# A change to a kernel

A Trainium2 kernel in raw Bass. Each change is traced through the code before it is run; then its result is given, and at the end why.

## The inputs

From the reference program:

~~~python
kernel_name = 'mk_vit_tower_d1_tok_img256_r4_ccaee5'
~~~

The reference program's inputs, by name, type and shape:

~~~text
x: float32 [4, 64, 56, 56]
L0_tok_w1: float32 [192, 64]
L0_tok_b1: float32 [192]
L0_tok_w2: float32 [64, 64]
L0_tok_b2: float32 [64]
L0_tok_pos_emb: float32 [7, 7]
L0_attn_Wq: float32 [64, 64]
L0_attn_Wk: float32 [64, 64]
L0_attn_Wv: float32 [64, 64]
L0_ffn_Wr: float32 [64, 8]
L0_ffn_br: float32 [8]
L0_ffn_W1: float32 [8, 64, 128]
L0_ffn_b1: float32 [8, 128]
L0_ffn_W2: float32 [8, 128, 64]
L0_ffn_b2: float32 [8, 64]
L0_ffn_gamma: float32 [64]
L0_ffn_beta: float32 [64]
~~~

## The kernel

This version passes the check below. Parts that the changes do not touch are left out, as marked.

~~~python
import math
import numpy as np
import concourse.bass as bass
from concourse import mybir
from contextlib import ExitStack
F32 = mybir.dt.float32
F16 = mybir.dt.float16
BF16 = mybir.dt.bfloat16
I32 = mybir.dt.int32
LOW = F16
ALU = mybir.AluOpType
ACT = mybir.ActivationFunctionType
AX = mybir.AxisListType
B, C, HT = 4, 64, 56
WS, NH = 4, 8
WT = WS * WS
# ... lines 17 to 19 left out
TILES = -(-NTOK // 128)
UT = 5
UPB = TILES // UT
UNITS = B * UPB
UP = UT * 4
UC = UP * WT
UTOK = UT * 128
HF = UTOK // 2
NE, NF = 8, 128
EPS = 1e-5
RW = HT + 2
RAWW = 6 + HT * RW + 2
KC = 512
NKC = 3
UPRIGHT = 12
# ... lines 35 to 41 stand in the diff
def constants():
    p = np.arange(128)
    c = np.zeros((128, C_END), np.float32)
    c[:, C_ID:C_ID + 128] = np.eye(128)
# ... lines 46 to 51 stand in the diff
    for t in range(TILES):
        for q in range(128):
            pair = 4 * t + q // 32
            if pair >= NPAIR:
                continue
            wi, wj = pair // (NW // 2), 2 * (pair % (NW // 2)) + q % 32 // 16
            qi, qj = q % WT // WS, q % WS
            for k in range(WT):
                ki, kj = k // WS, k % WS
                if (wi == NW - 1 and (qi >= half) != (ki >= half)) or (wj == NW - 1 and (qj >= half) != (kj >= half)):
                    edge[q, t, k] = -1e30
    c[:, C_EDGE:C_EDGE + TILES * WT] = edge.reshape(128, -1)
# ... lines 64 to 71 stand in the diff
        def sb(name, shape, dt=F32):
            return ctx.enter_context(nc.sbuf_tensor(name, shape, dt))
        def sem(name):
            return ctx.enter_context(nc.semaphore(name))
        two = ctx.enter_context(nc.psum_tensor("banks34", [128, 1024], F32))
        bank = [two[:, 512 * (i - 3):512 * (i - 3) + 512] if i in (3, 4) else ctx.enter_context(nc.psum_tensor(f"bank{i}", [128, 512], F32)) for i in range(8)]
        xw = sb("xw", [128, UNITS * UC])
        x3 = xw[:, :].rearrange("p (t c) -> p t c", c=C)
        h = sb("h", [128, B * TILES, C])
        xv = sb("xv", [128, B * TILES, C])
        xt = sb("xt", [128, B * TILES * 128], F16)
        cs = sb("cs", [128, C_END])
        id16 = sb("id16", [128, 128], F16)
        bias = sb("bias", [128, TILES, WT])
        wt = sb("wt", [128, W_END])
        posq = wt[:, W_POS:W_POS + WT]
        valid = sb("valid", [128, UT])
# ... lines 89 to 95 stand in the diff
        scr = sb("scr", [128, 22300])
        at = [0]
        def cut(n, dt=F32):
            words = n if dt in (F32, I32) else -(-n // 2)
            a = scr[:, at[0]:at[0] + words]
            at[0] += words
            assert at[0] <= 22300, at[0]
            return a if dt == F32 else a.bitcast(dt)
        raw = [cut(RAWW) for _ in range(2)]
        qb = [cut(UP * 32).rearrange("p (n q) -> p n q", q=32) for _ in range(2)]
# ... lines 106 to 114 stand in the diff
        ots = cut(384)
        xnu = cut(UTOK, F16).rearrange("p (t c) -> p t c", c=128)
        ln_s = sb("ln_s", [128, 8 * UT])
        ln_c = sb("ln_c", [128, UT * C])
        ln_q = sb("ln_q", [128, UT * C])
# ... lines 120 to 123 left out
        p32 = [cut(UTOK) for _ in range(NP)]
        qh = [cut(UTOK, F16) for _ in range(3)]
        ql = [cut(UTOK, F16) for _ in range(3)]
# ... lines 127 to 129 left out
        mxk = [cut(UT * (2 * NKC + 1)).rearrange("p (t k) -> p t k", k=2 * NKC + 1) for _ in range(2)]
        mq = cut(UT)
        zm = cut(UT * C, F16).rearrange("p (t c) -> p t c", c=C)
        xt3 = [cut(384) for _ in range(2)]
        hs = [[cut(UTOK) for _ in range(2)] for _ in range(2)]
        y1 = cut(UT * C)
        yo = [cut(UT * C).rearrange("p (t c) -> p t c", c=C) for _ in range(2)]
        y2 = [cut(UT * C) for _ in range(2)]
        w2f = ln_q[:, 0:C]
# ... lines 139 to 141 left out
        pick = [cut(128) for _ in range(NE)]
# ... lines 143 to 149 left out
        ln_c3 = [ln_c[:, :], cut(UT * C)]
# ... lines 151 to 155 left out
        an = sb("an", [128, 128])
# ... lines 157 to 162 left out
        ones = sb("ones", [128, 128])
        S = {n: sem(n) for n in (
# ... lines 165 to 168 left out
            "band_ordered",
# ... lines 170 to 172 left out
            "setup_done",
            "buffers_zeroed",
            "queries_projected",
            "keys_projected",
            "values_projected",
# ... lines 178 to 191 stand in the diff
            "win_out_picked",
            "win_out_transposed",
            "win_out_t_copied",
            "projection_ready",
            "residual_ready",
            "variance_ready",
            "root_ready",
            "tokens_normed",
            "tokens_transposed",
            "tokens_t_copied",
# ... lines 202 to 240 left out
        class Chain:
            def __init__(self, eng, name):
                self.eng, self.sem, self.n = eng, S[name], 0
            def __call__(self, ins, lag=0, meanwhile=None):
                self.n += 1
                ins.then_inc(self.sem, 1)
                if meanwhile:
# ... lines 248 to 253 stand in the diff
            return ap.to_broadcast(shape)
        def tk(ap, c=C):
            return ap.rearrange("p (t c) -> p t c", c=c)
        def unit_tiles(u):
            return slice(u * UT, u * UT + UT)
        PAIRS = UT * NKC
        def global_order():
# ... lines 261 to 264 left out
            for g, n in enumerate(per_group):
# ... lines 266 to 268 left out
            def pairs(n):
                got = []
                for _ in range(min(n, len(queue))):
# ... lines 272 to 276 left out
            work = [("Q", 0, 0), ("Q", 0, 1)] + [("M", 0, n) for n in range(PAIRS)] + [("L", 0, 0)]
            work += [("Q", 1, 0), ("Q", 1, 1), ("T", 0, 0), ("T", 0, 1)]
            for g in range(UNITS * GROUPS):
# ... lines 280 to 287 left out
                if r == 0 and j >= 1:
                    work += [("F", j - 1, 0)]
                work += [("V", j, GROUP * r + k) for k in range(GROUP)]
                work += pairs(per_group[g] - 1)
            return work + [("F", UNITS - 1, 0)]
# ... lines 293 to 296 left out
        def bank_order():
            free = {k: 0 for k in (0, 1, 2, 3, 5, 6, 7)}
            pe, reader, choice = 0, {"exp": 0, "max": 0}, {}
            for kind, i, n in global_work:
                if kind == "V":
                    pe += 526
                for part in range(WRITES[kind]):
# ... lines 304 to 310 left out
                    choice[kind, i, n, part] = k
            return choice
        bank_of = bank_order()
        job_of, njobs = {}, 0
        for kind, i, n in global_work:
# ... lines 316 to 322 stand in the diff
        def bands_needed(u):
            b, s_ = u // UPB, u % UPB
            return NW * b + min(NW, -(-UP * (s_ + 1) // (NW // 2)))
        def band_rows(u):
            s_ = u % UPB
            return list(range(8 * UT * s_ // NW, min(NW, 8 * UT * (s_ + 1) // NW)))
# ... lines 329 to 331 left out
        def out_bank(kind, i, n, part=0):
            return bank[bank_of[kind, i, n, part]]
# ... lines 334 to 341 left out
        def _(sp):
# ... lines 343 to 353 left out
            sp.dma_start(wt[:, :], wts).then_inc(S["win_weights_loaded"], 16)
# ... lines 355 to 363 left out
            for b in range(2, B):
                sp.wait_ge(S["band_ordered"], NW * (b - 1))
# ... lines 366 to 388 left out
        def _(g):
            ch = Chain(g, "gpsimd_chain")
            for b in range(B):
                ch(g.memset(xw[:, b * UPB * UC + NPAIR * WT:(b + 1) * UPB * UC], 0.0))
            ch(g.memset(ones[:, :], 1.0))
            ch(g.memset(nhalf[:, :], -0.5))
            ch(g.memset(valid[:, :], 1.0))
            ch(g.memset(valid[64:128, UT - 1:UT], 0.0))
            ch(g.memset(xv[:, :, 63:64], 1.0))
            ch(g.memset(xv.rearrange("p (b t) c -> p b t c", b=B)[64:128, :, TILES - 1, 63:64], 0.0))
            g.wait_ge(S["consts_loaded"], 16)
            g.tensor_copy(id16[:, :], ident).then_inc(S["setup_done"], 1)
            g.wait_ge(S["setup_done"], 1)
# ... lines 402 to 408 left out
            def order(b, wi):
                band = raw[b % 2][:, 6 + wi * WS * RW:6 + (wi + 1) * WS * RW].rearrange("p (i c) -> p i c", c=RW)
                src = band[:, :, 0:56].rearrange("p i (m q) -> p m i q", q=8)[:, :, :, 0:4]
                at0 = b * UPB * UC + wi * (NW // 2) * WT
                dst = xw[:, at0:at0 + (NW // 2) * WT].rearrange("p (m i q) -> p m i q", i=WS, q=WS)
                g.tensor_copy(dst, src).then_inc(S["band_ordered"], 1)
                g.wait_ge(S["band_ordered"], NW * b + wi + 1)
            def s_shift(u):
                g.wait_ge(S["scores_max_ready"], 2 * u + 2)
# ... lines 418 to 428 stand in the diff
                g.tensor_tensor(y, var, nhalf[:, :], ALU.pow).then_inc(S["root_ready"], 1)
            wrap(0, 0, HEAD_ROWS)
            for wi in range(NW):
                if wi == HEAD_ROWS // WS - 1:
                    wrap(0, HEAD_ROWS)
                order(0, wi)
                if wi == 5:
                    g.wait_ge(S["win_weights_loaded"], NW1)
                    g.tensor_tensor(bias[:, :, :], cs[:, C_EDGE:C_EDGE + TILES * WT].rearrange("p (t k) -> p t k", k=WT),
# ... lines 438 to 452 stand in the diff
                    if b < B:
                        if s_ == 0:
# ... lines 455 to 460 stand in the diff
                g.wait_ge(S["expert_input_ready"], i + 1)
                hu = h[:, unit_tiles(i), :]
                ch(g.tensor_tensor(hu, hu, bc(ber[:, :].rearrange("p (o c) -> p o c", o=1), [128, UT, C]), ALU.add))
            g.wait_ge(S["glob_weights_loaded"], NW2)
            for i in range(UNITS - 2):
                root(UNITS + i, ln_s[:, :])
                add_beta(i)
            root(2 * UNITS - 2, ln_s[:, :])
            add_beta(UNITS - 2)
            root(2 * UNITS - 1, ln_s[:, :])
            add_beta(UNITS - 1)
            def out_rest(u):
                g.wait_ge(S["out_normed"], u + 1)
                y3 = tk(y2[u % 2])
                ch(g.tensor_tensor(y3, y3, bc(gar[:, :].rearrange("p (o c) -> p o c", o=1), [128, UT, C]), ALU.mult))
                if u >= 2:
                    g.wait_ge(S[f"tokens_out{u % 2}"], 16 * (u // 2))
                g.tensor_tensor(yo[u % 2], y3, h[:, unit_tiles(u), :], ALU.add).then_inc(S["out_ready"], 1)
                g.wait_ge(S["out_ready"], u + 1)
            def add_second_bias(u):
                g.wait_ge(S["expert_input_transposed"], u + 1)
                g.wait_ge(S["second_weights_ready"], 2 * (u // UPB) + 2)
                x3u = x3[:, unit_tiles(u), :]
                g.tensor_tensor(x3u, x3u, bc(b2s[:, u // UPB, :].rearrange("p (o c) -> p o c", o=1), [128, UT, C]), ALU.add).then_inc(S["residual_biased"], 1)
            add_second_bias(0)
            add_second_bias(1)
            for u in range(UNITS):
                root(2 * UNITS + u, ln_s3[u % 2])
# ... lines 489 to 494 left out
        def _(a):
            ch = Chain(a, "scalar_chain")
            a.dma_start(cs[:, :], cst).then_inc(S["consts_loaded"], 16)
# ... lines 498 to 500 left out
            def out_t_copy(u):
                a.wait_ge(S["win_out_transposed"], u + 1)
                if u >= 1:
                    a.wait_ge(S["projection_ready"], u)
                a.activation(ots, bank[7][:, 0:384], ACT.Copy).then_inc(S["win_out_t_copied"], 1)
            def place_queries(u):
                a.wait_ge(S["queries_projected"], u + 1)
                if u >= 2:
                    a.wait_ge(S["win_scores_ready"], u - 1)
                for hf in range(2):
                    r = slice(64 * hf, 64 * hf + 64)
                    a.activation(qb[u % 2][r, :, 16 * hf:16 * hf + 16], halves(bank[0][r, 0:UC]), ACT.Identity,
                                 bias=bqs[r, :], scale=float(1 / math.sqrt(C / NH))).then_inc(S["queries_placed"], 1)
            def probs_t_copy(u):
                a.wait_ge(S["probs_transposed"], u + 1)
                if u >= 1:
                    a.wait_ge(S["win_out_ready"], u)
                a.activation(pts.rearrange("p n (w k) -> p n w k", k=WT)[:, :, 0::2, :],
                             two[:, 0:UTOK].rearrange("p (n w k) -> p n w k", w=2, k=WT), ACT.Copy).then_inc(S["probs_t_copied"], 1)
            def bias_keys(u):
# ... lines 521 to 523 left out
                a.activation(kk, bank[1][:, 0:UC], ACT.Identity, bias=bkc).then_inc(S["keys_biased"], 1)
            def win_exp(u):
                a.wait_ge(S["scores_shifted"], u + 1)
                if u >= 1:
                    a.wait_ge(S["probs_transposed"], u)
                a.activation(pn, s1, ACT.Exp).then_inc(S["win_exp_ready"], 1)
# ... lines 530 to 540 stand in the diff
                    a.wait_ge(S["win_out_ready"], u - 1)
                for q in range(4):
# ... lines 543 to 552 stand in the diff
            a.wait_ge(S["product_part_ready"], 3)
            a.wait_ge(S["window_phase_done"], 1)
            def q_high(i, hf):
                if i >= 3 and hf == 0:
                    a.wait_ge(S["energies_ready"], 2 * TILES * (i - 2))
                a.wait_ge(S["job_computed"], job_of["Q", i, hf, 0] + 1)
                a.activation(qh[i % 3][:, HF * hf:HF * hf + HF], out_bank("Q", i, hf)[:, 0:HF], ACT.Copy).then_inc(S["query_high"], 1)
            def unnorm(i):
# ... lines 561 to 563 left out
                for hf in range(2):
                    r = slice(64 * hf, 64 * hf + 64)
                    a.activation(un[r, HF * hf:HF * hf + HF], bank[4][r, 0:HF], ACT.Copy).then_inc(S["sums_copied"], 1)
            def exponentials(i, k):
# ... lines 568 to 572 left out
                for hf in range(2):
                    a.wait_ge(S["energies_ready"], 2 * g + hf + 1)
                    a.activation(p32[g % NP][:, HF * hf:HF * hf + HF], out_bank("E", i, k, hf)[:, 0:HF], ACT.Exp, scale=sc[:, 1:2]).then_inc(S["exp_ready"], 1)
            for kind, i, n in global_work:
                if kind == "Q":
                    q_high(i, n)
                elif kind == "E":
                    exponentials(i, n)
            unnorm(UNITS - 1)
            def pick_expert(n, e0, e1):
                for e in range(e0, e1):
# ... lines 584 to 586 left out
                    a.activation(pick[e], ident, ACT.Copy, scale=cf[:, m:m + 1]).then_inc(S["diagonal_ready"], 1)
# ... lines 588 to 593 left out
            for u in range(UNITS):
# ... lines 595 to 597 left out
                a.activation(xt3[u % 2], bank[0][:, 0:384], ACT.Copy).then_inc(S["expert_input_t_copied"], 1)
# ... lines 599 to 616 left out
                a.dma_start(dst, src).then_inc(S["out_stored"], 16)
        @block.tensor
        def _(t):
            t.wait_ge(S["win_weights_loaded"], NW1)
# ... lines 621 to 627 stand in the diff
            def queries(u):
                if u >= 3:
# ... lines 630 to 647 stand in the diff
                    t.wait_ge(S["values_placed"], 4 * u)
                for j in range(4):
                    for q in range(4):
                        at = C_REP + 32 * j
                        l = t.matmul(bank[3 + j // 2][32 * q:32 * q + 32, j % 2 * 160:j % 2 * 160 + 160].rearrange("p (n c) -> p n c", c=16),
                                     cs[:, at:at + 32], v2.rearrange("p (n c) -> p n c", c=C)[:, :, 16 * q:16 * q + 16], start=True, stop=True)
                l.then_inc(S["values_repeated"], 1)
            def scores(u):
# ... lines 656 to 669 stand in the diff
                l.then_inc(S["probs_transposed"], 1)
            def weighted_values(u):
                t.wait_ge(S["probs_t_copied"], u + 1)
                t.wait_ge(S["values_placed"], 4 * u + 4)
                t.wait_ge(S["queries_placed"], 2 * min(u + 3, UNITS))
                if u >= 1:
                    t.wait_ge(S["win_out_picked"], u)
                for p in range(UP):
# ... lines 678 to 690 stand in the diff
            def project(u):
                t.wait_ge(S["win_out_t_copied"], u + 1)
                for j in range(3):
                    l = t.matmul(bank[7][:, 128 * j:128 * j + 128], ots[:, 128 * j:128 * j + 128], w2b, start=True, stop=True)
# ... lines 695 to 701 stand in the diff
                    dst = bank[2][:, :].bitcast(F16)[:, i * 128:i * 128 + 128]
                    if u % UPB * UT + i < UPRIGHT:
                        l = t.transpose(dst, xnu[:, i, :], id16[:, :])
                    else:
                        t.transpose(dst[0:64], xnu[:, i, 64:128], id16[:, :])
# ... lines 707 to 714 stand in the diff
            t.wait_ge(S["glob_weights_centred"], 3)
            t.wait_ge(S["tokens_t_copied"], UNITS)
            t.matmul(bank[2][:, 0:128], wq2[:, :], wk2[:, :], start=True, stop=True).then_inc(S["glob_products_ready"], 1)
            t.transpose(bank[3][:, 0:64], wv2[:, :], cs[0:64, C_ID:C_ID + 64]).then_inc(S["glob_products_ready"], 1)
            t.wait_ge(S["product_part_ready"], 3)
            t.wait_ge(S["window_phase_done"], 1)
            t.wait_ge(S["tokens_t_copied"], UNITS)
            last_exp, last_use = {}, {}
            def freed(kind, i, n, part=0):
                k = bank_of[kind, i, n, part]
# ... lines 725 to 728 left out
                last_exp[k], last_use[k] = (2 * (i * TILES + n) + part + 1, 0) if kind == "E" else (0, job_of[kind, i, n, part] + 1)
# ... lines 730 to 736 left out
            def q_max(i, n):
                tt, kc = n // NKC, n % NKC
# ... lines 739 to 741 left out
                for side in range(2):
                    r = slice(64 * side, 64 * side + 64)
                    c0 = (i // UPB * TILES + UPRIGHT * side) * 128 + kc * KC
                    t.matmul(pair[side][:, 0:KC], qh[i % 3][r, tt * 128:tt * 128 + 128], xt[r, c0:c0 + KC], start=True, stop=True).then_inc(S["job_computed"], 1)
# ... lines 746 to 751 left out
            def max_rows(i, hf):
                t.wait_ge(S["maxima_ready"], i + 1)
                bk_ = freed("T", i, hf)
                for c0 in (0, 128, 256):
                    lo = hf * HF + c0
                    n = min(128, HF - c0)
                    while n > 0:
                        tt, p0 = lo // 128, lo % 128
# ... lines 760 to 820 left out
            t.matmul(bank[6][0:B, 32:32 + NE], ones[0:B, 0:B], rt[0:B, 0:NE], start=True, stop=True).then_inc(S["router_step_tensor"], 1)
            keep_warm(bank[2], 36)
            t.wait_ge(S["router_step_vector"], 3)
            t.matmul(bank[6][:, 64:64 + 4 * B * NE], ones[0:B, :], cf[0:B, :], start=True, stop=True).then_inc(S["router_step_tensor"], 1)
# ... lines 825 to 878 left out
        def _(v_):
            v = v_
            ch = Chain(v, "vector_chain")
            NORM = 6
            def norm_stage(n, j, src, dst, masked, signal=None, meanwhile=None):
                s, m, q, var, y = (ln_s[:, k * UT:(k + 1) * UT] for k in range(5))
                c3, q3 = tk(ln_c[:, :]), tk(ln_q[:, :])
                if j == 0:
                    ch(v.tensor_reduce(s, src, AX.X, ALU.add), 0, meanwhile)
                    ch(v.tensor_scalar(m, s, 1.0 / C, None, ALU.mult), 0, meanwhile)
                elif j == 1:
                    ch(v.tensor_tensor(c3, src, bc(m.rearrange("p (t o) -> p t o", o=1), [128, UT, C]), ALU.subtract), 0, meanwhile)
                elif j == 2:
                    ch(v.tensor_tensor(q3, c3, c3, ALU.mult), 0, meanwhile)
                elif j == 3:
                    ch(v.tensor_reduce(q, q3, AX.X, ALU.add), 0, meanwhile)
                elif j == 4:
                    v.tensor_scalar(var, q, 1.0 / C, EPS, ALU.mult, ALU.add).then_inc(S["variance_ready"], 1)
                else:
                    v.wait_ge(S["root_ready"], n + 1)
                    if masked:
                        ch(v.tensor_tensor(y, y, valid[:, :], ALU.mult))
                    n = dst.shape[-1]
                    l = v.tensor_tensor(dst, c3[:, :, 0:n], bc(y.rearrange("p (t o) -> p t o", o=1), [128, UT, n]), ALU.mult)
                    if signal is None:
                        ch(l)
                    else:
                        l.then_inc(signal, 1)
            def split(src, dst, n):
                ch(v.tensor_copy(dst[:, :, 0:n], src[:, :, 0:n]))
                return v.tensor_tensor(dst[:, :, C:C + n], src[:, :, 0:n], dst[:, :, 0:n], ALU.subtract)
            ch(v.memset(o, 0.0))
            ch(v.memset(pts, 0.0))
            ch(v.memset(v2, 0.0))
            ch(v.memset(xnu[:, :, :], 1.0))
# ... lines 914 to 926 stand in the diff
                for i, n in ((0, 4), (1, 1)):
                    dst = s1[:, 512 * i:512 * i + 128 * n].rearrange("p (t h k) -> p t h k", h=NH, k=WT)
                    src = bank[5 + i][:, 0:128 * n].rearrange("p (t h k) -> p t h k", h=NH, k=WT)
# ... lines 930 to 948 stand in the diff
                v.tensor_reduce(mx, s1.rearrange("p (n k) -> p n k", k=WT), AX.X, ALU.max).then_inc(S["scores_max_ready"], 1)
            def residual(u):
                v.wait_ge(S["projection_ready"], u + 1)
# ... lines 952 to 1002 stand in the diff
                    l = v.tensor_scalar(wgt[:, 64 * hf:64 * hf + 64], wgt[:, 64 * hf:64 * hf + 64], wgt[:, 63:64], None, ALU.subtract)
                    if hf:
                        ch(l)
# ... lines 1006 to 1008 left out
            ch(v.tensor_tensor(wvx[:, 64:66], cs[:, C_ID + 63:C_ID + 65], cs[:, C_ID + 127:C_ID + 129], ALU.add))
            ch(v.tensor_copy(an[:, :], bank[2][:, 0:128]))
            v.tensor_reduce(sc[:, 0:1], an[:, :], AX.X, ALU.max, apply_absolute_value=True).then_inc(S["product_max_ready"], 1)
            v.wait_ge(S["product_max_ready"], 2)
            ch(v.tensor_scalar(sc[:, 1:2], sc[:, 1:2], 1e-30, None, ALU.max))
            ch(v.reciprocal(sc[:, 2:3], sc[:, 1:2]))
            ch(v.tensor_scalar(an[:, :], an[:, :], sc[:, 2:3], None, ALU.mult))
            for j in range(3):
                v.tensor_copy(a3[:, j, :], an[:, :]).then_inc(S["product_part_ready"], 1)
                if j < 2:
                    v.wait_ge(S["product_part_ready"], j + 1)
                    ch(v.tensor_tensor(an[:, :], an[:, :], a3[:, j, :], ALU.subtract))
            v.wait_ge(S["tokens_t_copied"], UNITS)
            v.wait_ge(S["win_out_ready"], UNITS)
# ... lines 1023 to 1025 left out
            def q_low(i, hf):
                v.wait_ge(S["query_high"], 2 * i + hf + 1)
                c = slice(HF * hf, HF * hf + HF)
                v.tensor_tensor(ql[i % 3][:, c], out_bank("Q", i, hf)[:, 0:HF], qh[i % 3][:, c], ALU.subtract).then_inc(S["job_used"], 1)
            def k_max(i, n, side):
# ... lines 1031 to 1034 left out
                v.tensor_reduce(mxk[i % 2][:, n // NKC, k:k + 1], out_bank("M", i, n, side)[:, 0:KC], AX.X, ALU.max).then_inc(S["job_used"], 1)
# ... lines 1036 to 1039 left out
            def q_shift(i, n):
                v.wait_ge(S["job_computed"], job_of["T", i, n, 0] + 1)
                c = slice(HF * n, HF * n + HF)
                v.tensor_tensor(qh[i % 3][32:64, c], out_bank("T", i, n)[32:64, 0:HF], qh[i % 3][32:64, c], ALU.add).then_inc(S["job_used"], 1)
            def top(i):
# ... lines 1045 to 1048 left out
                v.tensor_scalar(zm[:, :, 63:64], mq.rearrange("p (t o) -> p t o", o=1), -1.0, None, ALU.mult).then_inc(S["maxima_ready"], 1)
            def close(i):
# ... lines 1051 to 1058 left out
                hu = h[:, unit_tiles(i), :]
# ... lines 1060 to 1089 left out
            v.tensor_scalar(acc3t[0:64, :], bank[4][0:64, 384:384 + B], 1.0 / NTOK, None, ALU.mult).then_inc(S["router_step_vector"], 1)
# ... lines 1091 to 1093 left out
            def softmax(src, dst, k):
                ch(v.tensor_reduce(R(2, 1), src, AX.X, ALU.max))
                v.tensor_scalar(R(3), src, R(2, 1), None, ALU.subtract).then_inc(S["logits_shifted"], 1)
# ... lines 1097 to 1115 left out
            v.tensor_scalar(R(17, 2), R(10)[:, 0:2], R(10)[:, 0:1], None, ALU.subtract).then_inc(S["logits_shifted"], 1)
# ... lines 1117 to 1137 left out
            for e in range(NE):
                v.tensor_scalar(pick1[e], ident, cf[:, NE + e:NE + e + 1], None, ALU.mult).then_inc(S["diagonal_ready_vector"], 1)
# ... lines 1140 to 1144 left out
            def choose(n):
# ... lines 1146 to 1154 left out
                v.tensor_scalar(w2s[:, n, :], w2p, gt, None, ALU.mult).then_inc(S["second_weights_ready"], 1)
            choose(0)
            choose(1)
            def norm_tail(u):
                y = ln_s3[u % 2][:, 4 * UT:5 * UT]
                v.wait_ge(S["root_ready"], 2 * UNITS + u + 1)
# ... lines 1161 to 1164 left out
            for u in range(UNITS):
# ... lines 1166 to 1175 left out
                c3, q3 = tk(ln_c3[u % 2]), tk(ln_q[:, :])
                ch(v.tensor_reduce(s, y3, AX.X, ALU.add))
                ch(v.tensor_scalar(m, s, 1.0 / C, None, ALU.mult))
                ch(v.tensor_tensor(c3, y3, bc(m.rearrange("p (t o) -> p t o", o=1), [128, UT, C]), ALU.subtract))
                ch(v.tensor_tensor(q3, c3, c3, ALU.mult))
                if u >= 1:
                    norm_tail(u - 1)
                ch(v.tensor_reduce(q, q3, AX.X, ALU.add))
                v.tensor_scalar(var, q, 1.0 / C, EPS, ALU.mult, ALU.add).then_inc(S["variance_ready"], 1)
            norm_tail(UNITS - 1)
_W = ["x", "wts", "Wq", "Wk", "Wv", "Wr", "br", "W1", "b1_t", "W2", "fb2", "gamma", "beta", "cst"]
def kernel(**i):
    import concourse.bacc as bacc
    from concourse.bass_utils import run_bass_kernel_spmd as run
    a = {k: np.asarray(v) for k, v in i.items()}
    w1 = a["L0_tok_w1"].reshape(C, 3, C)
    b1 = a["L0_tok_b1"].reshape(C, 3)
    he = np.arange(C).reshape(C // NH, NH).T.reshape(-1)
    wts = np.zeros((128, W_END), a["x"].dtype)
    for hf in range(2):
        r = slice(64 * hf, 64 * hf + 64)
        for c, m in ((W_Q, w1[:, 0]), (W_K, w1[:, 1]), (W_O, a["L0_tok_w2"])):
            wts[r, c + 64 * hf:c + 64 * hf + 64] = m.T
        wts[r, W_BQ], wts[r, W_BK] = b1[:, 0], b1[:, 1]
# ... lines 1200 to 1206 stand in the diff
    given = {
        "x": a["x"], "wts": wts, "Wq": a["L0_attn_Wq"], "Wk": a["L0_attn_Wk"], "Wv": a["L0_attn_Wv"],
        "Wr": a["L0_ffn_Wr"], "br": a["L0_ffn_br"].reshape(1, NE), "W1": a["L0_ffn_W1"], "b1_t": a["L0_ffn_b1"].T, "W2": a["L0_ffn_W2"],
        "fb2": a["L0_ffn_b2"], "gamma": a["L0_ffn_gamma"].reshape(1, C), "beta": a["L0_ffn_beta"].reshape(1, C), "cst": constants(),
# ... lines 1211 to 1213 left out
    for name in _W:
        arrays[f"in_{name}"] = np.ascontiguousarray(given[name])
# ... lines 1216 to 1221 left out
~~~

## The check

Each version is built for the chip and then run in the instruction-level simulator with its race detector on. The run must end, and the outputs must be finite and agree with the reference within bounds. A version can fail by a data race, a semaphore race, a deadlock, NaN or inf, wrong values, a read of memory that it has not written, or a refusal by the build. The simulator fills memory that was never written with NaN and refuses most reads of bytes that still belong to an earlier tile.

## Change 1, to the kernel above

~~~diff
--- before.py
+++ after.py
@@ -35,7 +35,7 @@
 REST = NTOK - 128 * UPRIGHT - KC * NKC
 CAPACITY = float(math.ceil(B * NTOK * 1.25 / NE))
 HEAD_ROWS = 20
-C_ID, C_REP, C_HEAD, C_EDGE = 0, 128, 256, 264
+C_ID, C_REP, C_HEAD, C_BLOCK, C_EDGE = 0, 128, 256, 264, 272
 C_RANK = C_EDGE + TILES * WT
 C_DIAG = C_RANK + NE
 C_END = C_DIAG + B
@@ -46,6 +46,7 @@
     m = np.arange(32)
     for j in range(4):
         c[:, C_REP + 32 * j:C_REP + 32 * j + 32] = (p[:, None] // 64 == m[None] // WT) & (p[:, None] % 64 // WT == j) & (p[:, None] % WT == m[None] % WT)
+    c[:, C_BLOCK:C_BLOCK + NH] = p[:, None] // WT == np.arange(NH)[None]
     c[:, C_HEAD:C_HEAD + NH] = p[:, None] % NH == np.arange(NH)[None]
     half = WS // 2
     edge = np.zeros((128, TILES, WT), np.float32)
@@ -64,8 +65,8 @@
     c[:, C_RANK:C_RANK + NE] = NE - np.arange(NE)[None]
     c[:, C_DIAG:C_DIAG + B] = p[:, None] == np.arange(B)[None]
     return c
-W_Q, W_K, W_V, W_O, W_BV, W_B2, W_POS, W_BQ, W_BK = 0, 128, 256, 384, 512, 576, 640, 656, 657
-W_END = 658
+W_Q, W_K, W_V, W_O, W_BV, W_B2, W_POS, W_BQ, W_BK = 0, 128, 256, 384, 512, 513, 577, 593, 594
+W_END = 595
 def vit_tower(nc, x, wts, Wq, Wk, Wv, Wr, br, W1, b1_t, W2, fb2, gamma, beta, cst, out, tok):
     ctx = ExitStack()
     with ctx:
@@ -89,7 +90,7 @@
         nhalf = sb("nhalf", [128, UT])
         wqb, wkb, wvb, w2b = (wt[:, c:c + 128] for c in (W_Q, W_K, W_V, W_O))
         bqc, bkc = wt[:, W_BQ:W_BQ + 1], wt[:, W_BK:W_BK + 1]
-        bvr, b2r = wt[:, W_BV:W_BV + C], wt[:, W_B2:W_B2 + C]
+        bvc, b2r = wt[0:C, W_BV:W_BV + 1], wt[:, W_B2:W_B2 + C]
         bqs = sb("bqs", [128, 1])
         acc3 = sb("acc3", [128, B - 1, C])
         ident = cs[:, C_ID:C_ID + 128]
@@ -106,9 +107,9 @@
         km = cut(UP * 128).rearrange("p (n h k) -> p n h k", h=NH, k=WT)
         v2 = cut(2 * UC)
         kk = cut(UC)
-        vb = [cut(2 * UP * C).rearrange("p (n c) -> p n c", c=C) for _ in range(2)]
+        vb = [cut(2 * UP * (C + NH)).rearrange("p (n c) -> p n c", c=C + NH) for _ in range(2)]
         s1 = cut(UTOK)
-        mx, den, rden = (cut(UT * NH) for _ in range(3))
+        mx, rden = (cut(UT * NH) for _ in range(2))
         pn = cut(UTOK)
         pts = cut(UP * 3 * WT).rearrange("p (n k) -> p n k", k=3 * WT)
         o = cut(6 * C)
@@ -178,14 +179,17 @@
             "queries_placed",
             "keys_biased",
             "key_head_masked",
-            "values_biased",
+            "values_copied",
             "values_repeated",
+            "value_bias_ready",
+            "value_bias_projected",
+            "tokens_scaled",
+            "tokens_high",
             "values_placed",
             "win_scores_ready",
             "scores_max_ready",
             "scores_shifted",
             "win_exp_ready",
-            "win_probs_ready",
             "probs_transposed",
             "probs_t_copied",
             "win_out_ready",
@@ -248,6 +252,12 @@
                     meanwhile()
                 if self.n > lag:
                     self.eng.wait_ge(self.sem, self.n - lag)
+            def mark(self, ins):
+                self.n += 1
+                ins.then_inc(self.sem, 1)
+                return self.n
+            def done(self, n):
+                self.eng.wait_ge(self.sem, n)
         def halves(ap):
             return ap.rearrange("p (n q) -> p n q", q=WT)
         def bc(ap, shape):
@@ -316,7 +326,7 @@
             for part in range(0 if kind == "E" else WRITES[kind]):
                 job_of[kind, i, n, part] = njobs
                 njobs += 1
-        STAGES = 6
+        STAGES = 8
         def unit_of(it, stage):
             u = it - stage
             return u if 0 <= u < UNITS else None
@@ -418,11 +428,22 @@
                 s = s1.rearrange("p (n k) -> p n k", k=WT)
                 g.tensor_tensor(s, s, bc(mx.rearrange("p (n o) -> p n o", o=1), [128, UT * NH, WT]), ALU.subtract).then_inc(S["scores_shifted"], 1)
                 g.wait_ge(S["scores_shifted"], u + 1)
-            def p_norm(u):
-                g.wait_ge(S["win_exp_ready"], 2 * u + 2)
-                g.tensor_tensor(pn.rearrange("p (n k) -> p n k", k=WT), pn.rearrange("p (n k) -> p n k", k=WT),
-                                bc(rden.rearrange("p (n o) -> p n o", o=1), [128, UT * NH, WT]), ALU.mult).then_inc(S["win_probs_ready"], 1)
-                g.wait_ge(S["win_probs_ready"], u + 1)
+            def scale_tokens(u):
+                y = ln_s[:, 4 * UT:5 * UT]
+                g.wait_ge(S["root_ready"], u + 1)
+                if u % UPB == UPB - 1:
+                    ch(g.tensor_tensor(y, y, valid[:, :], ALU.mult))
+                xvu = xv[:, unit_tiles(u), 0:63]
+                g.tensor_tensor(xvu, tk(ln_c[:, :])[:, :, 0:63], bc(y.rearrange("p (t o) -> p t o", o=1), [128, UT, 63]), ALU.mult).then_inc(S["tokens_scaled"], 1)
+                if u >= 1:
+                    g.wait_ge(S["tokens_transposed"], u)
+                if u % UPB == UPB - 1:
+                    ch(g.tensor_copy(xnu[:, :, 63:128:64], bc(valid[:, :].rearrange("p (t o) -> p t o", o=1), [128, UT, 2])))
+                elif u % UPB == 0 and u:
+                    ch(g.tensor_copy(xnu[:, :, 63:128:64], ones[:, 0:2 * UT].rearrange("p (t o) -> p t o", o=2)))
+                g.wait_ge(S["tokens_scaled"], u + 1)
+                g.tensor_copy(xnu[:, :, 0:63], xvu).then_inc(S["tokens_high"], 1)
+                g.wait_ge(S["tokens_high"], u + 1)
             def root(n, stats):
                 var, y = (stats[:, k * UT:(k + 1) * UT] for k in (3, 4))
                 g.wait_ge(S["variance_ready"], n + 1)
@@ -438,15 +459,6 @@
                                     bc(posq.rearrange("p (o k) -> p o k", o=1), [128, TILES, WT]), ALU.add).then_inc(S["setup_done"], 1)
                     g.wait_ge(S["setup_done"], 2)
             for it in range(UNITS + STAGES):
-                u = unit_of(it, 5)
-                if u is not None:
-                    root(u, ln_s[:, :])
-                u = unit_of(it, 3)
-                if u is not None:
-                    p_norm(u)
-                u = unit_of(it, 2)
-                if u is not None:
-                    s_shift(u)
                 u = unit_of(it, 1)
                 if u is not None:
                     b, s_ = u // UPB + 1, u % UPB
@@ -455,6 +467,13 @@
                             wrap(b)
                         for wi in range(3 * s_, min(NW, 3 * s_ + 3)):
                             order(b, wi)
+                u = unit_of(it, 2)
+                if u is not None:
+                    s_shift(u)
+                u = unit_of(it, 5)
+                if u is not None:
+                    root(u, ln_s[:, :])
+                    scale_tokens(u)
             g.wait_ge(S["product_max_ready"], 1)
             g.partition_all_reduce(sc[:, 1:2], sc[:, 0:1], 128, bass.bass_isa.ReduceOp.max).then_inc(S["product_max_ready"], 1)
             def add_beta(i):
@@ -530,11 +549,6 @@
             def tokens_t_copy(u):
                 a.wait_ge(S["tokens_transposed"], u + 1)
                 a.activation(xt[:, u * UTOK:(u + 1) * UTOK], bank[2][:, :].bitcast(F16)[:, 0:UTOK], ACT.Copy).then_inc(S["tokens_t_copied"], 1)
-            def out_copy(u):
-                a.wait_ge(S["win_out_ready"], u + 1)
-                if u >= 1:
-                    a.wait_ge(S["win_out_transposed"], u)
-                a.activation(o[:, 0:UT * C], bank[0][:, 0:UT * C], ACT.Copy).then_inc(S["win_out_picked"], 1)
             def place_values(u):
                 a.wait_ge(S["values_repeated"], u + 1)
                 if u >= 2:
@@ -543,10 +557,20 @@
                     r = slice(32 * q, 32 * q + 32)
                     a.activation(vb[u % 2][r, :, 16 * q:16 * q + 16].rearrange("p (i n) c -> p i n c", i=2),
                                  two[r, :].rearrange("p (i n) -> p i n", i=2)[:, :, 0:UC].rearrange("p i (n c) -> p i n c", c=16), ACT.Copy).then_inc(S["values_placed"], 1)
+            def copy_values(u):
+                a.wait_ge(S["values_projected"], u + 1)
+                if u >= 1:
+                    a.wait_ge(S["values_repeated"], u)
+                for odd in range(2):
+                    r = slice(64 * odd, 64 * odd + 64)
+                    a.activation(v2[r].rearrange("p (n k c) -> p n k c", k=2, c=8)[:, :, odd, :],
+                                 bank[2][r, 0:UC].rearrange("p (n c) -> p n c", c=8), ACT.Copy).then_inc(S["values_copied"], 1)
             a.wait_ge(S["buffers_zeroed"], 1)
+            a.wait_ge(S["setup_done"], 1)
+            a.activation(an[0:C, :], ones[0:C, :], ACT.Copy, scale=bvc).then_inc(S["value_bias_ready"], 1)
             for it in range(UNITS + STAGES):
-                for stage, work in ((4, out_t_copy), (1, place_queries), (3, probs_t_copy), (1, bias_keys), (2, win_exp),
-                                    (5, tokens_t_copy), (3, out_copy), (1, place_values)):
+                for stage, work in ((3, win_exp), (7, tokens_t_copy), (1, bias_keys), (2, place_values), (1, copy_values),
+                                    (4, out_t_copy), (3, probs_t_copy), (1, place_queries)):
                     u = unit_of(it, stage)
                     if u is not None:
                         work(u)
@@ -621,7 +645,10 @@
             t.wait_ge(S["consts_loaded"], 16)
             t.wait_ge(S["setup_done"], 1)
             t.wait_ge(S["buffers_zeroed"], 1)
+            t.wait_ge(S["value_bias_ready"], 1)
+            t.matmul(bank[7][:, 0:C], an[0:C, :], w2b[0:C, 0:C], start=True, stop=True).then_inc(S["value_bias_projected"], 1)
             def keys(u):
+                t.wait_ge(S["band_ordered"], bands_needed(u))
                 if u >= 1:
                     t.wait_ge(S["keys_biased"], u)
                 t.matmul(bank[1][:, 0:UC], wkb, xw[:, u * UC:(u + 1) * UC], start=True, stop=True).then_inc(S["keys_projected"], 1)
@@ -630,18 +657,17 @@
                     t.wait_ge(S["win_out_picked"], u - 2)
                 t.matmul(bank[0][:, 0:UC], wqb, xw[:, u * UC:(u + 1) * UC], start=True, stop=True).then_inc(S["queries_projected"], 1)
             def values_of_unit(u):
-                t.wait_ge(S["band_ordered"], bands_needed(u))
-                if u >= 1:
-                    t.wait_ge(S["values_biased"], 2 * u)
-                if u >= 5:
-                    t.wait_ge(S["tokens_t_copied"], u - 4)
+                if u >= 1:
+                    t.wait_ge(S["values_copied"], 2 * u)
+                if u >= 6:
+                    t.wait_ge(S["tokens_t_copied"], u - 5)
                 for j in range(UT):
                     for odd in range(2):
                         l = t.matmul(bank[2][64 * odd:64 * odd + 64, C * j:C * j + C], xw[:, u * UC + 64 * j:u * UC + 64 * j + 64],
                                      wvb[:, C * odd:C * odd + C], start=True, stop=True)
                 l.then_inc(S["values_projected"], 1)
             def repeat_values(u):
-                t.wait_ge(S["values_biased"], 2 * u + 2)
+                t.wait_ge(S["values_copied"], 2 * u + 2)
                 if u >= 2:
                     t.wait_ge(S["probs_t_copied"], u - 1)
                 if u >= 1:
@@ -656,14 +682,16 @@
                 t.wait_ge(S["queries_placed"], 2 * u + 2)
                 t.wait_ge(S["key_head_masked"], 8 * u + 8)
                 if u >= 1:
-                    t.wait_ge(S["scores_max_ready"], 2 * u)
+                    t.wait_ge(S["scores_max_ready"], 2 * u - 1)
                 for p in range(UP):
                     tt, q = p // 4, p % 4
                     l = t.matmul(bank[5 + tt // 4][32 * q:32 * q + 32, tt % 4 * 128:tt % 4 * 128 + 128],
                                  qb[u % 2][:, p, :], km[:, p, :, :], start=True, stop=True)
                 l.then_inc(S["win_scores_ready"], 1)
             def probs_turn(u):
-                t.wait_ge(S["win_probs_ready"], u + 1)
+                t.wait_ge(S["win_exp_ready"], u + 1)
+                if u >= 1:
+                    t.wait_ge(S["probs_t_copied"], u)
                 t.wait_ge(S["values_placed"], 4 * min(u + 2, UNITS))
                 for i in range(UT):
                     l = t.transpose(bank[3 + i // 4][:, i % 4 * 128:i % 4 * 128 + 128], pn[:, i * 128:i * 128 + 128], ident)
@@ -678,13 +706,12 @@
                     tt, q = p // 4, p % 4
                     w0 = 10 * q + 2 * tt
                     for w in range(2):
-                        l = t.matmul(bank[0][32 * q:32 * q + 32, tt * C:tt * C + C], pts[:, p, WT * w:WT * w + 2 * WT], vb[u % 2][:, w0 + w, :],
+                        l = t.matmul(bank[0][32 * q:32 * q + 32, tt * (C + NH):(tt + 1) * (C + NH)], pts[:, p, WT * w:WT * w + 2 * WT], vb[u % 2][:, w0 + w, :],
                                      start=w == 0, stop=w == 1)
                 l.then_inc(S["win_out_ready"], 1)
             def out_turn(u):
                 t.wait_ge(S["win_out_picked"], u + 1)
-                if u >= 1:
-                    t.wait_ge(S["residual_ready"], u)
+                t.wait_ge(S["residual_ready"], u + 1)
                 for j in range(3):
                     l = t.transpose(bank[7][:, 128 * j:128 * j + 128], o[:, 128 * j:128 * j + 128], ident)
                 l.then_inc(S["win_out_transposed"], 1)
@@ -695,7 +722,7 @@
                 l.then_inc(S["projection_ready"], 1)
             def tokens_turn(u):
                 t.wait_ge(S["tokens_normed"], u + 1)
-                t.wait_ge(S["values_biased"], 2 * min(u + 5, UNITS))
+                t.wait_ge(S["values_copied"], 2 * min(u + 6, UNITS))
                 if u >= 1:
                     t.wait_ge(S["tokens_t_copied"], u)
                 for i in range(UT):
@@ -707,8 +734,8 @@
                         l = t.transpose(dst[64:128], xnu[:, i, 0:64], id16[:, :])
                 l.then_inc(S["tokens_transposed"], 1)
             for it in range(UNITS + STAGES):
-                for stage, work in ((1, keys), (1, queries), (3, probs_turn), (4, project), (5, tokens_turn), (3, weighted_values),
-                                    (1, repeat_values), (0, values_of_unit), (1, scores), (3, out_turn)):
+                for stage, work in ((4, out_turn), (1, queries), (3, probs_turn), (0, keys), (6, tokens_turn), (4, project),
+                                    (1, repeat_values), (3, weighted_values), (1, scores), (0, values_of_unit)):
                     u = unit_of(it, stage)
                     if u is not None:
                         work(u)
@@ -914,13 +941,20 @@
             for b_ in qb:
                 ch(v.memset(b_, 0.0))
             ch(v.memset(vb[0], 0.0))
-            v.memset(vb[1], 0.0).then_inc(S["buffers_zeroed"], 1)
+            ch(v.memset(vb[1], 0.0))
             v.wait_ge(S["consts_loaded"], 16)
+            for n, b_ in enumerate(vb):
+                l = v.tensor_copy(b_[:, :, C:C + NH], bc(cs[:, C_BLOCK:C_BLOCK + NH].rearrange("p (o h) -> p o h", o=1), [128, 2 * UP, NH]))
+                if n == 0:
+                    ch(l)
+            l.then_inc(S["buffers_zeroed"], 1)
             v.wait_ge(S["win_weights_loaded"], NW1)
+            v.wait_ge(S["value_bias_projected"], 1)
+            v.tensor_tensor(b2r, bank[7][:, 0:C], b2r, ALU.add).then_inc(S["residual_ready"], 1)
             def biased_scores(u):
                 v.wait_ge(S["win_scores_ready"], u + 1)
                 if u >= 1:
-                    v.wait_ge(S["win_exp_ready"], 2 * u)
+                    v.wait_ge(S["win_exp_ready"], u)
                 if u == 0:
                     v.wait_ge(S["setup_done"], 2)
                 t0 = u % UPB * UT
@@ -930,19 +964,10 @@
                     bb = bc(bias[:, t0 + 4 * i:t0 + 4 * i + n, :].rearrange("p t (o k) -> p t o k", o=1), [128, n, NH, WT])
                     l = v.tensor_tensor(dst, src, bb, ALU.add)
                     if i == 0:
-                        ch(l, 1)
+                        part = ch.mark(l)
                     else:
                         l.then_inc(S["scores_max_ready"], 1)
-                return ch.n
-            def bias_values(u):
-                v.wait_ge(S["values_projected"], u + 1)
-                if u >= 1:
-                    v.wait_ge(S["values_repeated"], u)
-                for odd in range(2):
-                    r = slice(64 * odd, 64 * odd + 64)
-                    v.tensor_tensor(v2[r].rearrange("p (j n k c) -> p j n k c", j=UT, k=2, c=8)[:, :, :, odd, :],
-                                    bank[2][r, 0:UC].rearrange("p (j n c) -> p j n c", j=UT, c=8),
-                                    bc(bvr[r].rearrange("p (o n c) -> p o n c", o=1, c=8), [64, UT, 8, 8]), ALU.add).then_inc(S["values_biased"], 1)
+                return part
             def score_max(u, part):
                 v.wait_ge(S["vector_chain"], part)
                 v.wait_ge(S["scores_max_ready"], 2 * u + 1)
@@ -952,51 +977,72 @@
                 hu = h[:, unit_tiles(u), :]
                 v.tensor_tensor(hu, bank[7][:, 0:UT * C].rearrange("p (t c) -> p t c", c=C),
                                 bc(b2r.rearrange("p (o c) -> p o c", o=1), [128, UT, C]), ALU.add).then_inc(S["residual_ready"], 1)
-            def scaled_tokens(u):
+            def out_scale(u):
+                v.wait_ge(S["win_out_ready"], u + 1)
+                sums = bank[0][:, 0:UT * (C + NH)].rearrange("p (t c) -> p t c", c=C + NH)
+                return ch.mark(v.reciprocal(tk(rden, NH), sums[:, :, C:C + NH]))
+            def normed_out(u, scaled):
+                sums = bank[0][:, 0:UT * (C + NH)].rearrange("p (t c) -> p t c", c=C + NH)
+                if u >= 1:
+                    v.wait_ge(S["win_out_transposed"], u)
+                ch.done(scaled)
+                v.tensor_tensor(o[:, 0:UT * C].rearrange("p (t h d) -> p t h d", h=NH, d=8), sums[:, :, 0:C].rearrange("p t (h d) -> p t h d", d=8),
+                                bc(rden.rearrange("p (t h o) -> p t h o", h=NH, o=1), [128, UT, NH, 8]), ALU.mult).then_inc(S["win_out_picked"], 1)
+            def low_tokens(u):
+                v.wait_ge(S["tokens_high"], u + 1)
                 xvu = xv[:, unit_tiles(u), 0:63]
-                norm_stage(u, NORM - 1, h[:, unit_tiles(u), :], xvu, u % UPB == UPB - 1)
-                if u >= 1:
-                    v.wait_ge(S["tokens_transposed"], u)
-                if u % UPB == UPB - 1:
-                    ch(v.tensor_copy(xnu[:, :, 63:128:64], bc(valid[:, :].rearrange("p (t o) -> p t o", o=1), [128, UT, 2])))
-                elif u % UPB == 0 and u:
-                    ch(v.tensor_copy(xnu[:, :, 63:128:64], ones[:, 0:2 * UT].rearrange("p (t o) -> p t o", o=2)))
-                split(xvu, xnu, 63).then_inc(S["tokens_normed"], 1)
+                v.tensor_tensor(xnu[:, :, C:C + 63], xvu, xnu[:, :, 0:63], ALU.subtract).then_inc(S["tokens_normed"], 1)
             def head_key(u, hh):
                 v.tensor_scalar(km[:, :, hh, :], halves(kk), cs[:, C_HEAD + hh:C_HEAD + hh + 1], None, ALU.mult).then_inc(S["key_head_masked"], 1)
+            s_, m_, q_, var_ = (ln_s[:, k * UT:(k + 1) * UT] for k in range(4))
+            c3_, q3_ = tk(ln_c[:, :]), tk(ln_q[:, :])
             for it in range(UNITS + STAGES):
-                us, un_, uk, uh, ux = (unit_of(it, z) for z in (2, 1, 1, 4, 5))
+                uo, us, ul, ux, uk = (unit_of(it, z) for z in (4, 2, 5, 6, 1))
+                def masks(h0):
+                    if uk is not None:
+                        if h0 == 0:
+                            v.wait_ge(S["keys_biased"], uk + 1)
+                            if uk >= 1:
+                                v.wait_ge(S["win_scores_ready"], uk)
+                        for hh in range(h0, h0 + 2):
+                            head_key(uk, hh)
+                if uo is not None:
+                    scaled = out_scale(uo)
+                if ul is not None:
+                    hu = h[:, unit_tiles(ul), :]
+                    v.wait_ge(S["residual_ready"], ul + 2)
+                    summed = ch.mark(v.tensor_reduce(s_, hu, AX.X, ALU.add))
+                if uo is not None:
+                    normed_out(uo, scaled)
                 if us is not None:
                     part = biased_scores(us)
-                if un_ is not None:
-                    bias_values(un_)
+                if ul is not None:
+                    ch.done(summed)
+                    meant = ch.mark(v.tensor_scalar(m_, s_, 1.0 / C, None, ALU.mult))
                 if ux is not None:
-                    scaled_tokens(ux)
+                    low_tokens(ux)
+                if ul is not None:
+                    ch.done(meant)
+                    if ul >= 1:
+                        v.wait_ge(S["tokens_scaled"], ul)
+                    centred = ch.mark(v.tensor_tensor(c3_, hu, bc(m_.rearrange("p (t o) -> p t o", o=1), [128, UT, C]), ALU.subtract))
                 if us is not None:
                     score_max(us, part)
-                if uh is not None:
-                    residual(uh)
-                heads = list(range(NH)) if uk is not None else []
-                def next_key(n=1):
-                    if len(heads) == NH:
-                        v.wait_ge(S["keys_biased"], uk + 1)
-                        if uk >= 1:
-                            v.wait_ge(S["win_scores_ready"], uk)
-                    for hh in heads[0:n]:
-                        head_key(uk, hh)
-                    del heads[0:n]
-                if uh is not None:
-                    hu = h[:, unit_tiles(uh), :]
-                    v.wait_ge(S["residual_ready"], uh + 1)
-                    for j in range(NORM - 1):
-                        norm_stage(uh, j, hu, None, False, None, next_key)
-                next_key(NH)
-                if us is not None:
-                    v.wait_ge(S["win_exp_ready"], 2 * us + 1)
-                    if us >= 1:
-                        v.wait_ge(S["win_probs_ready"], us)
-                    ch(v.tensor_reduce(den, pn.rearrange("p (n k) -> p n k", k=WT), AX.X, ALU.add))
-                    v.reciprocal(rden, den).then_inc(S["win_exp_ready"], 1)
+                masks(0)
+                if ul is not None:
+                    ch.done(centred)
+                    squared = ch.mark(v.tensor_tensor(q3_, c3_, c3_, ALU.mult))
+                masks(2)
+                if ul is not None:
+                    ch.done(squared)
+                    summed = ch.mark(v.tensor_reduce(q_, q3_, AX.X, ALU.add))
+                masks(4)
+                if ul is not None:
+                    ch.done(summed)
+                    v.tensor_scalar(var_, q_, 1.0 / C, EPS, ALU.mult, ALU.add).then_inc(S["variance_ready"], 1)
+                masks(6)
+                if uo is not None:
+                    residual(uo)
             v.wait_ge(S["glob_weights_loaded"], NW2)
             for wgt in (wq2, wk2, wv2):
                 for hf in (1, 0):
@@ -1200,7 +1246,7 @@
         heads = w1[he, 2].T.reshape(C, 4, 2, 8)
         for odd in range(2):
             wts[r, W_V + 64 * odd + 32 * hf:W_V + 64 * odd + 32 * hf + 32] = heads[:, :, odd].reshape(C, 32)
-            wts[64 * odd:64 * odd + 64, W_BV + 32 * hf:W_BV + 32 * hf + 32] = b1[he, 2].reshape(4, 2, 8)[:, odd].reshape(32)
+    wts[0:C, W_BV] = b1[he, 2]
     wts[:, W_B2:W_B2 + C] = a["L0_tok_b2"]
     for q in range(WT):
         wts[q::WT, W_POS:W_POS + WT] = a["L0_tok_pos_emb"][3 - q // WS:7 - q // WS, 3 - q % WS:7 - q % WS].reshape(-1)
~~~

### Trace

1. Hunks in order.
- Constants: `C_BLOCK` at 264, `C_EDGE` moved to 272. `W_BV` becomes one column, and `W_END` is 595.
- Buffers: `vb` has 72 columns per entry, `den` goes, `bvc` is 64 partitions.
- Semaphores: `values_copied`, `value_bias_ready`, `value_bias_projected`, `tokens_scaled` and `tokens_high` replace `values_biased` and `win_probs_ready`.
- `Chain.mark/done` are added, and `STAGES` is 8.
- GpSimd: `p_norm` goes, `scale_tokens` comes, and the loop is reordered.
- ScalarE: `out_copy` goes, `copy_values` comes, a bias write into `an` is added, and the stage list is new.
- TensorE: a bias matmul into bank 7, new waits, 72-column outputs in bank 0, new order.
- VectorE: block columns, `b2r` update, `out_scale`, `normed_out`, `low_tokens`, interleaved norm.
- Host: `wts[0:C, W_BV]`.

2. Sizes. NW=14, NPAIR=98, TILES=25, UNITS=20, UC=320, UTOK=640. The scratch in words is 2·3256=6512, qb 1280 (7792), km 2560 (10352), v2 640, kk 320 (11312), vb 2·40·72=5760 (17072), s1 640, mx and rden 80, pn 640 (18432), pts 960, o and ots 768, xnu 320, which makes 20480. The limit is 22300. Bank 0 output ends at 5·72=360 fp32, inside one 512-column bank. `wt` columns run 512, 513..576, 577..592, 593, 594 without overlap.

3. Is the deferred division right? The `vb` row p belongs to head p//16, since `place_values` writes columns 16q..16q+15 in rows 32q..32q+31. `C_BLOCK` is `p // WT == h`, so column 64+h sums the exponentials of head h. The maximum was subtracted, so every sum is at least about 1. `place_values` never touches columns 64..71, which are written after both memsets and before `buffers_zeroed`. The `rden` view broadcasts over d within h. The algebra holds.

4. Is the value bias in the right order? The old bias at position h·8+d was `b1[he]` split by odd heads, and the new column is `b1[he, 2]` straight. The matmul gives `an[0:64].T @ w2b[0:64,0:64]`, every row b·W2ᵀ, as `w2b` rows 0..63, columns 0..63 hold `m.T`. Normalised weights sum to 1, so adding it to `b2r` is equal. K=64 operands both start at partition 0.

5. Start-up. ScalarE waits `buffers_zeroed` 1 and `setup_done` 1, so `ones` is written. Lines 498 to 500, which would show its wait for the weights behind `bvc`, are left out. No printed line sets `bqs` either; the missing wait is not shown as a fault. TensorE waits `value_bias_ready`, VectorE waits `value_bias_projected`. VectorE increments `buffers_zeroed` before that wait, so there is no cycle. `residual_ready` becomes 1.

6. Offset of `residual_ready`. `out_turn(u)` waits u+1: bias plus residuals 0..u-1. Unit 0 waits 1, so bank 7 is free of the bias read. The norm of unit ul waits ul+2, met by residual(ul) one trip earlier. `residual(0)` reads the new `b2r` after projection, which followed that increment. Closed.

7. Bank 0. At trip it TensorE does queries(it-1) after `win_out_picked` ≥ it-3. For it=10, queries(9) waits 7, so units 0..6 are picked, and weighted_values(6) was the last write. Then weighted_values(7) waits `queries_placed` 20, units 0..9. `out_scale` also reads bank 0, but `ch.done(scaled)` precedes `normed_out`, whose completion gives `win_out_picked`. Units 0..2 of queries have no picked wait, but weighted_values(0) comes at it=3 after queries(2), and scores waits `queries_placed` each trip. For the last unit `min(u+3, UNITS)` gives 40. No overlap.

8. Bank 2. At it=10, tokens_turn(4) waits `values_copied` 20, units 0..9, and `tokens_t_copied` 4. values_of_unit(10) waits `tokens_t_copied` 5, unit 4. That copy is in ScalarE trip 11, behind win_exp(8). Does this deadlock? win_exp(8) needs scores_shifted(8), from GpSimd trip 10 after VectorE's score_max(8), whose scores came from TensorE trip 9; and probs_transposed 8, from probs_turn(7), earlier in TensorE trip 10. ScalarE trip 10 needs keys(9), values(9), out_turn(6), probs_turn(7) and queries(9), all issued before values_of_unit(10). No cycle.

9. Banks 3 and 4. probs_turn(7) at trip 10 waits `values_placed` 36, units 0..8, and the last repeat was unit 8. repeat_values(9) waits `probs_t_copied` 8 and `values_placed` 36. At it=3, probs_turn(0) needs 8, from place_values(0) and (1) at ScalarE trips 2 and 3. `v2` is rewritten only after `values_repeated` ≥ u. Safe.

10. Banks 5 and 6. `scores(u)` waits only `2 * u - 1`, the second add of unit u-1. Is the first add, on `vector_chain`, covered? `scores(u)` also waits `key_head_masked` 8u+8. The VectorE masks of unit u follow `score_max(u-1)`, which waits `vector_chain` for `part`. The first add is therefore complete before bank 5 is rewritten.

11. `s1`, `pn`, `o`. `biased_scores(u)` waits `win_exp_ready` u, now one increment per unit. `win_exp` waits `probs_transposed` u. `normed_out` waits `win_out_transposed` u. `rden` is rewritten after win_out_ready u+1, and weighted_values(u) waited `win_out_picked` u. Each reuse is covered.

12. Norm handoff. `c3_` of unit u waits `tokens_scaled` u, which also implies root and the variance write of u-1 are finished; this covers `var_` and `q_`. `s_`, `m_` and `q3_` are covered by done(meant), done(centred), done(squared). The Trainium skill says VectorE's DRAIN does not secure a same-engine read-after-write; each such read here has a `done` or, for `hu`, the wait on `residual_ready`. Marks: scaled n, summed n+1, part n+2, meant n+3; each wait names its own count, and increments come from one strict-FIFO engine.

13. `xnu`. GpSimd waits `tokens_transposed` u before columns 63, 127 and 0..62. `low_tokens` waits `tokens_high` u+1, then writes 64..126. tokens_turn waits `tokens_normed`. Unit 4 writes `valid`, unit 5 restores ones. GpSimd touches no PSUM here. Its trip-it wait for tokens_turn(it-6) relies on VectorE's low_tokens(it-6), fed by GpSimd trip it-1. No cycle.

14. Bands. keys(u) now carries the wait: keys(9) needs 28, done at GpSimd trip 5. Values, queries and keys of a unit follow on the same engine. bank 1 waits `keys_biased` u. The tail: tokens_t_copy(19) is trip 26, below 28.

15. Weighing. No fault was met. The riskiest new access is the rewrite of bank 5 by `scores(u)` under the weaker wait `2 * u - 1`, closed by `key_head_masked`, 8u+8, after `score_max`. The remaining doubt is in left-out lines: the weight wait on ScalarE and any other reader of `residual_ready`. The forecast is a pass.

Verdict before the run: it passes the check (chance of passing: 83 in 100).

### Result

The version passed the check. It also gave the right result on a Trainium2 chip.

## Why change 1 passed

A near version failed with a data race:

~~~text
RaceCondition: Single-core race (core 0)
READ(ones) without proper synchronization with prior op WRITE(ones) which is Pool instruction #9, but this READ is only synchronized with Pool instructions through #4.
Prior Instruction I-215 :  PL Memset wait:S[gpsimd_chain]>=4 out=[dt.float32@ones_set:[[128, 128], [1, 128]]] mode=Const constant=1065353216  update:S[gpsimd_chain]++1
Current Instruction I-910 : ACT Activation wait:S[buffers_zeroed]>=1 out=[dt.float32@an_set:[[128, 64], [1, 128]]] in=[dt.float32@ones_set:[[128, 64], [1, 128]], 0, dt.float32@wt_set+512:[[595, 64], [1, 1]], 0] func=ActivationFunctionType.Copy  update:S[value_bias_ready]++1
~~~

From that version to this one:

~~~diff
--- before.py
+++ after.py
@@ -444,4 +444,5 @@
                 g.wait_ge(S["tokens_scaled"], u + 1)
                 g.tensor_copy(xnu[:, :, 0:63], xvu).then_inc(S["tokens_high"], 1)
+                g.wait_ge(S["tokens_high"], u + 1)
             def root(n, stats):
                 var, y = (stats[:, k * UT:(k + 1) * UT] for k in (3, 4))
@@ -566,4 +567,5 @@
                                  bank[2][r, 0:UC].rearrange("p (n c) -> p n c", c=8), ACT.Copy).then_inc(S["values_copied"], 1)
             a.wait_ge(S["buffers_zeroed"], 1)
+            a.wait_ge(S["setup_done"], 1)
             a.activation(an[0:C, :], ones[0:C, :], ACT.Copy, scale=bvc).then_inc(S["value_bias_ready"], 1)
             for it in range(UNITS + STAGES):
~~~

The easiest place to break is the new start-up read `a.activation(an[0:C, :], ones[0:C, :], ACT.Copy, scale=bvc)`. `ones` is filled on Pool by `ch(g.memset(ones[:, :], 1.0))`, while `buffers_zeroed` is raised by VectorE after its own memsets and block copies, so it carries no order against that Pool memset.

The added `a.wait_ge(S["setup_done"], 1)` supplies it. Each Pool memset goes through `ch`, which with lag 0 waits for its own completion. Only then does `g.tensor_copy(id16[:, :], ident)` raise `setup_done`.

The near version lacked that wait. Its message names the pair: I-215, the memset of `ones` (constant 1065353216, which is 1.0), and I-910, the activation waiting only `S[buffers_zeroed]>=1`. It says the read is synchronized with Pool only through #4, while the write is #9. Where that order through #4 comes from is not printed. The other differing line, `g.wait_ge(S["tokens_high"], u + 1)`, is not named by this message; a version lacking it alone is not run.

The deciding rule comes from the message and the code: a cross-engine read needs a wait that follows the writer's completion. The Trainium skill's overview also states that engines synchronize only through semaphores. The passing version also gave the right result on the chip.

The trace in hindsight. The forecast was right. Step 5 decided it: `setup_done` 1, "so `ones` is written", is exactly the order the near version lacked. It did not say that `buffers_zeroed` alone would fail.

Step 12 is loose in one place: it has `q3_` covered by `done(squared)`, but that wait only orders the write of `q3_` before the reduce that reads it. The next unit's rewrite of `q3_` is covered by the `done(summed)` after that reduce, so the code is safe. In step 7, `min(u+3, UNITS)` gives 20 for the last unit; the wait, twice that, is 40. Recounted: the 20480 scratch words, 360 columns in bank 0, 28 bands for keys(9), the wait of 36 on `values_placed`, and `2 * u - 1` with `8 * u + 8`.

Step 15 ranked the bank 5 rewrite as riskiest; its closing by `score_max` before the masks holds. Step 5 left the wait for the weights behind `bvc` open, in left-out lines, and step 15 left other readers of `residual_ready` open. The pass shows neither fails the check; the chip run showed right output.

To carry over. When a change makes one engine read at start-up a buffer that another engine fills, check that the wait before the read follows the completion of that write, and not only a third engine's similar set-up.
